# A change to a kernel

A Trainium2 kernel in raw Bass. Each change is traced through the code before it is run; then its result is given, and at the end why.

## The inputs

From the reference program:

~~~python
kernel_name = 'mk_macaron_d1_jaxref_r8_c6a4de'
~~~

The reference program's inputs, by name, type and shape:

~~~text
L0_attn_x: float32 [8, 1024, 128]
L0_attn_Wq: float32 [128, 128]
L0_attn_Wk: float32 [128, 128]
L0_attn_Wv: float32 [128, 128]
L0_attn_Wo: float32 [128, 128]
L0_attn_bo: float32 [128]
L0_ffn_Wg: float32 [8, 128, 512]
L0_ffn_Wu: float32 [8, 128, 512]
L0_ffn_Wd: float32 [8, 512, 128]
~~~

## The kernel

This version passes the check below. Parts that the changes do not touch are left out, as marked.

~~~python
from collections import defaultdict
from contextlib import ExitStack
import concourse.bass as bass
from concourse import mybir
P = 128
F32 = mybir.dt.float32
F16 = mybir.dt.float16
I32 = mybir.dt.int32
ALU = mybir.AluOpType
ACT = mybir.ActivationFunctionType
AX = mybir.AxisListType
LN_EPS = 1e-5
ATT_EPS = 1e-5
HEADS = 16
W_EXP = 4
H_EXP = 2 * (7 + W_EXP + 1) - 15
EXP_MASK = 0x7F800000
LAG = 4
PACE = 12
ATT_STEP = 104
NORM_LEAD = 16
def macaron_program(nc, x_d, wq_d, wk_d, wv_d, wo_d, bo_d, wg_d, wu_d, wd_d, out_d):
    B, L, E = x_d.shape
    X, _, FF = wg_d.shape
    D = E // HEADS
    T = 512
    TT = T // P
    BB = L // T
    NB = B * BB
    SL = FF // P
    NC = X * SL
    NP = 4
    assert E == P and BB == 2 and FF % P == 0 and L % T == 0 and X % NP == 0
    order = [(1, 0), (1, 1), (1, 2), (1, 3), (2, 0), (1, 4), (2, 1), (1, 5), (2, 2), (1, 6), (1, 7)]
    order += [(2, b) for b in range(3, B)]
    segs = [(f, b * BB + j) for f, b in order for j in range(BB)]
    seg_of = {fb: s for s, fb in enumerate(segs)}
    NS = len(segs)
    NU = NS * NC
    assert B == 8 and len(seg_of) == 2 * NB
    pe_at, act_at, dve_at, pool_at, sp_at = (defaultdict(list) for _ in range(5))
    held = {}
    def take(t, kind, i, units=2):
        while any(t + k in held for k in range(units)):
            t += 1
        held.update({t + k: (kind, i) for k in range(units)})
        pe_at[t].append((kind, i))
        return t
    for s, (f, blk) in enumerate(segs):
        at = NC * s - NORM_LEAD
        if s:
            dve_at[at].append(("stats", s))
            dve_at[at + 1].append(("aggr", s))
            pool_at[at + 1].append(("rstd", s))
            dve_at[at + 3].append(("shift", s))
            for t in range(TT):
                act_at[at + 4 + t].append(("norm", TT * s + t))
            t = take(at + 10, "norm_T", s)
            act_at[t + 1].append(("xn_hi", s))
            dve_at[t + 1].append(("xn_lo", s))
        t = take(NC * (s + 1) + LAG + 1, "out_T", s)
        dve_at[t + 1].append(("resid", s))
        if f == 2:
            sp_at[t + 2].append(("out", s))
    for i, w in enumerate("qkvo"):
        t = take(12 + 12 * i, "watt_T", i)
        act_at[t + 1].append(("watt_copy", i))
        if w != "o":
            dve_at[t + 2].append(("watt_max", i))
            t = take(t + 4, "watt_spread", i)
            dve_at[t + 1].append(("watt_scale", i))
            act_at[t + 3].append(("watt_hi", i))
            dve_at[t + 4].append(("watt_lo", i))
    first = NC * BB + LAG + 5
    exp_at = []
    for b in range(B):
        at = first + ATT_STEP * b
        assert at >= NC * (seg_of[1, b * BB + BB - 1] + 1) + LAG + 4
        t = at
        for j in range(BB):
            a, u = b * BB + j, at + 4 * j
            dve_at[u].append(("att_stats", a))
            dve_at[u + 1].append(("att_aggr", a))
            pool_at[u + 1].append(("att_rstd", a))
            dve_at[u + 3].append(("att_shift", a))
            for i in range(TT):
                act_at[u + 4 + i].append(("att_norm", TT * a + i))
            pool_at[u + 9].append(("x_bias", a))
            t = take(max(t, u + 10), "att_T", a)
            act_at[t + 1].append(("xa_hi", a))
            dve_at[t + 1].append(("xa_lo", a))
            t += 3
        for j in range(BB):
            a = b * BB + j
            t = take(t, "proj_k", a)
            act_at[t + 1].append(("k_evac", a))
            t = take(t + 2, "proj_q", a)
            act_at[t + 1].append(("q_evac", a))
            t += 2
        for j in range(BB):
            t = take(t, "proj_v", b * BB + j)
            act_at[t + 1].append(("v_evac", b * BB + j))
            t += 2
        act_at[t].append(("exp", b))
        exp_at.append(t)
        for j in range(BB):
            a = b * BB + j
            dve_at[t + 2 + j].append(("phi_k", a))
            dve_at[t + 4 + j].append(("phi_q", a))
            dve_at[t + 6 + 2 * j].append(("z_scan", a))
            pool_at[t + 7 + 2 * j].append(("q_z", a))
            u = take(t + 10 + 2 * j, "den", a)
            act_at[u + 1].append(("den_evac", a))
        sp_at[t + 4].append(("store_k", b))
        sp_at[t + 6].append(("store_q", b))
        t0 = t + 11
        for d in range(D):
            r, t = b * D + d, t0 + PACE * d
            sp_at[max(t - PACE, t0 - 4)].append(("k_rep", r))
            sp_at[max(t - PACE, t0 - 4)].append(("q_rep", r))
            pool_at[t].append(("k_v", r))
            dve_at[t + 2].append(("kv_scan", BB * r))
            dve_at[t + 4].append(("kv_scan", BB * r + 1))
            dve_at[t + 6].append(("q_state", r))
            if d:
                pool_at[t + 7].append(("num_add", r))
            dve_at[t + 8].append(("recip", r))
        t = t0 + PACE * D - 2
        for j in range(BB):
            a = b * BB + j
            dve_at[t + j].append(("att_out", a))
            u = take(t + 3 + j, "wo", a)
            dve_at[u + 1].append(("att_resid", a))
        assert u + 1 <= NC * seg_of[2, b * BB] - NORM_LEAD
    for x in range(1, X):
        for w, lead in (("g", -1), ("u", 0), ("d", 5)):
            act_at[SL * (x - 1) + lead].append(("w" + w + "_hi", x))
            dve_at[SL * (x - 1) + lead + 1].append(("w" + w + "_lo", x))
    FIRST, LAST = -1, NU + LAG + 8
    down_in = defaultdict(list)
    later = {}
    for n in range(NU):
        later[n + LAG] = n + LAG + (n % NC == 0)
    for t in exp_at:
        later.update({t - 2: t + 1, t - 1: t + 1, t: t + 2})
    for n in range(NU):
        down_in[max(later[n + LAG], max(down_in, default=0))].append(n)
    consumer = {"norm_T": "xn_lo", "out_T": "resid", "att_T": "xa_lo", "proj_k": "k_evac", "proj_q": "q_evac",
                "proj_v": "v_evac", "den": "den_evac", "wo": "att_resid", "watt_T": "watt_copy",
                "watt_spread": "watt_scale", "spread": "w_scale"}
    turns = [("norm_T", 0), ("spread", 0), ("spread", 1), ("spread", 2)]
    turns += [held[t] for t in sorted(held) if held.get(t - 1) != held[t]]
    turn = {use: i for i, use in enumerate(turns)}
    with ExitStack() as ctx:
        def sb(name, shape, dt=F32):
            return ctx.enter_context(nc.sbuf_tensor(name, shape, dt))
        wg_hi, wg_lo = sb("wg_hi", [P, NC * P], F16), sb("wg_lo", [P, NC * P], F16)
        wu_hi, wu_lo = sb("wu_hi", [P, NC * P], F16), sb("wu_lo", [P, NC * P], F16)
        wd_hi, wd_lo = sb("wd_hi", [P, NC * P], F16), sb("wd_lo", [P, NC * P], F16)
        x_tok = sb("x_tok", [P, NB * TT, E])
        n_raw = NC * P
        NR = 3
        names = [("k_act", L), ("k_lin", L), ("q_act", L), ("q_lin", L), ("v_T", L), ("rden", L), ("num", L),
                 ("k_rep", NR * L), ("q_rep", NR * L), ("kv", NR * L)]
        arena = sb("arena", [P, max(3 * n_raw, sum(n for _, n in names))])
        raw_g, raw_u, raw_d = (arena[:, i * n_raw:(i + 1) * n_raw] for i in range(3))
        part, at = {}, 0
        for name, n in names:
            part[name] = arena[:, at:at + n]
            at += n
        ka, kl, qa, ql = part["k_act"], part["k_lin"], part["q_act"], part["q_lin"]
        v_T, rden, num = part["v_T"], part["rden"], part["num"]
        def ring(name, i):
            return part[name][:, i % NR * L:(i % NR + 1) * L]
        silu_sb = sb("silu_sb", [P, 3, T])
        NH = 8
        h_hi, h_lo = sb("h_hi", [P, NH, T], F16), sb("h_lo", [P, NH, T], F16)
        NX = 3
        xn_hi, xn_lo = sb("xn_hi", [P, NX, T], F16), sb("xn_lo", [P, NX, T], F16)
        down_sb = sb("down_sb", [P, T])
        xn_tok = sb("xn_tok", [P, 4, T])
        xa_hi, xa_lo = sb("xa_hi", [P, BB, T], F16), sb("xa_lo", [P, BB, T], F16)
        stats = sb("stats", [P, 4, TT, 6])
        mean_var = sb("mean_var", [P, 4, TT, 2])
        var_eps, rstd = sb("var_eps", [P, 4, TT]), sb("rstd", [P, 4, TT])
        shift = sb("shift", [P, 4, TT])
# ... lines 187 to 192 left out
        watt_lo = [sb(f"w{w}_lo", [P, P], F16) for w in "qkv"]
# ... lines 194 to 197 left out
        def col(i):
            return scal[:, i:i + 1]
        amax_row, amax_all, pow2, scale, unscale = ([col(6 * k + i) for i in range(6)] for k in range(5))
        h_scale, gu_unscale, out_scale = col(30), col(31), col(32)
        G, U, DN, Q, K, V = range(6)
        psum = [ctx.enter_context(nc.psum_tensor(f"bank{i}", [P, T], F32)) for i in range(8)]
        NG, NUP = 3, 3
        gate_ps, up_ps, down_ps, misc_ps = psum[0:3], psum[3:6], psum[6], psum[7]
        rep_d = nc.dram_tensor("rep_scratch", (B, 2, P, L), F32, kind="Internal").ap()
        sems = {}
        def sem(name):
            if name not in sems:
                sems[name] = ctx.enter_context(nc.semaphore(name))
            return sems[name]
        x_rows = x_d.rearrange("b l e -> (b l) e")
        out_rows = out_d.rearrange("b l e -> (b l) e")
        def block_rows(rows, blk):
            return rows[blk * T:(blk + 1) * T, :].rearrange("(t p) e -> p t e", p=P)
        def x_block(blk):
            return x_tok[:, blk * TT:(blk + 1) * TT, :]
        def x_flat(blk):
            return x_block(blk).rearrange("p t e -> p (t e)")
        def cols(j, n=T):
            return slice(j * n, (j + 1) * n)
        def added(r):
            return BB * (r // D * (D - 1) + r % D)
        block = ctx.enter_context(nc.Block())
        @block.sync
        def _(sp):
            def load_x(blk):
                sp.dma_start(x_block(blk), block_rows(x_rows, blk)).then_inc(sem(f"x_in{blk}"), 16)
            load_x(0)
            step = n_raw // NP
# ... lines 231 to 240 left out
            for i, src in enumerate((wq_d, wk_d, wv_d, wo_d)):
                sp.dma_start(watt_raw[i][:, :], src).then_inc(sem(f"watt_in{i}"), 16)
            sp.dma_start(bo_all[:, :], bo_d.rearrange("(a e) -> a e", a=1).to_broadcast([P, E])).then_inc(sem("bo_in"), 16)
            for blk in range(2, NB):
                load_x(blk)
            for n in range(FIRST, LAST):
                for kind, i in sp_at[n]:
                    if kind == "store_k":
                        sp.wait_ge(sem("phi_k"), BB * (i + 1))
                        sp.dma_start(rep_d[i, 0, :, :], ka).then_inc(sem("store_k"), 16)
                    elif kind == "store_q":
                        sp.wait_ge(sem("phi_q"), BB * (i + 1))
                        sp.dma_start(rep_d[i, 1, :, :], qa).then_inc(sem("store_q"), 16)
                    elif kind == "k_rep":
                        b, d = divmod(i, D)
                        sp.wait_ge(sem("store_k"), 16 * (b + 1))
                        if i >= NR:
                            sp.wait_ge(sem("k_v"), BB * (i - NR + 1))
                        src = rep_d[b, 0, :, :].rearrange("(h d) t -> h d t", d=D)[:, d:d + 1, :]
                        sp.dma_start(ring("k_rep", i), src.to_broadcast([HEADS, D, L])).then_inc(sem(f"k_rep{i % NR}"), 16)
                    elif kind == "q_rep":
                        b, d = divmod(i, D)
                        sp.wait_ge(sem("store_q"), 16 * (b + 1))
                        if i >= NR:
                            sp.wait_ge(sem("q_state"), i - NR + 1)
                        src = rep_d[b, 1, :, :].rearrange("(h d) t -> h d t", d=D)[:, d:d + 1, :]
                        sp.dma_start(ring("q_rep", i), src.to_broadcast([HEADS, D, L])).then_inc(sem(f"q_rep{i % NR}"), 16)
                    elif kind == "out":
                        blk = segs[i][1]
                        sp.wait_ge(sem("resid"), i + 1)
                        sp.dma_start(block_rows(out_rows, blk), x_block(blk)).then_inc(sem("out"), 16)
            sp.wait_ge(sem("out"), 16 * NB)
        @block.tensor
        def _(pe):
            def take_turn(kind, i):
                before = turn[kind, i] - 1
                if before >= 0:
                    was, k = turns[before]
                    pe.wait_ge(sem(consumer[was]), k + 1)
            def spread(i):
                pe.wait_ge(sem("w_diag"), i + 1)
                take_turn("spread", i)
                pe.matmul(misc_ps[:, 0:P], ones[:, :], max_diag[:, :], start=True, stop=True).then_inc(sem("spread"), 1)
            def norm_T(s):
                pe.wait_ge(sem("norm"), TT * (s + 1))
                take_turn("norm_T", s)
                for t in range(TT):
                    made = pe.transpose(misc_ps[:, cols(t, P)], xn_tok[:, s % 2, cols(t, P)], ident[:, :])
                made.then_inc(sem("norm_T"), 1)
            def gate(n):
                s, c = divmod(n, NC)
                i, bank = s % NX, gate_ps[n % NG]
                if c == 0:
                    pe.wait_ge(sem("xn_lo"), s + 1)
                if s == 0 and c % SL == 0:
                    pe.wait_ge(sem("wg_lo"), c // SL + 1)
                if n >= NG:
                    pe.wait_ge(sem("silu"), n - NG + 1)
                pe.matmul(bank[:, :], wg_hi[:, cols(c, P)], xn_hi[:, i, :], start=True, stop=False)
                pe.matmul(bank[:, :], wg_hi[:, cols(c, P)], xn_lo[:, i, :], start=False, stop=False)
                pe.matmul(bank[:, :], wg_lo[:, cols(c, P)], xn_hi[:, i, :], start=False, stop=True).then_inc(sem("gate"), 1)
            def up(n):
                s, c = divmod(n, NC)
                i, bank = s % NX, up_ps[n % NUP]
                if s == 0 and c % SL == 0:
                    pe.wait_ge(sem("wu_lo"), c // SL + 1)
                if n >= NUP:
                    pe.wait_ge(sem("h_lo"), n - NUP + 1)
                pe.matmul(bank[:, :], wu_hi[:, cols(c, P)], xn_hi[:, i, :], start=True, stop=False)
                pe.matmul(bank[:, :], wu_hi[:, cols(c, P)], xn_lo[:, i, :], start=False, stop=False)
                pe.matmul(bank[:, :], wu_lo[:, cols(c, P)], xn_hi[:, i, :], start=False, stop=True).then_inc(sem("up"), 1)
            def down(n):
                s, c = divmod(n, NC)
                i = n % NH
                pe.wait_ge(sem("h_lo"), n + 1)
                if s == 0 and c % SL == 0:
                    pe.wait_ge(sem("wd_lo"), c // SL + 1)
                if c == 0 and s:
                    pe.wait_ge(sem("down_evac"), s)
                pe.matmul(down_ps[:, :], wd_lo[:, cols(c, P)], h_hi[:, i, :], start=c == 0, stop=False)
                pe.matmul(down_ps[:, :], wd_hi[:, cols(c, P)], h_hi[:, i, :], start=False, stop=False)
                pe.matmul(down_ps[:, :], wd_hi[:, cols(c, P)], h_lo[:, i, :], start=False, stop=c == NC - 1
                          ).then_inc(sem("down"), 1)
            def project(w, j):
                pe.matmul(misc_ps[:, :], watt_hi[w][:, :], xa_hi[:, j, :], start=True, stop=False)
                pe.matmul(misc_ps[:, :], watt_hi[w][:, :], xa_lo[:, j, :], start=False, stop=False)
                return pe.matmul(misc_ps[:, :], watt_lo[w][:, :], xa_hi[:, j, :], start=False, stop=True)
# ... lines 328 to 350 left out
                        made.then_inc(sem("out_T"), 1)
                    elif kind == "att_T":
                        pe.wait_ge(sem("att_norm"), TT * (i + 1))
# ... lines 354 to 356 left out
                        made.then_inc(sem("att_T"), 1)
                    elif kind == "proj_k":
                        pe.wait_ge(sem("xa_lo"), i + 1)
                        pe.wait_ge(sem("watt_lo"), 2)
# ... lines 361 to 363 left out
                        pe.wait_ge(sem("watt_lo"), 1)
# ... lines 365 to 367 left out
                        pe.wait_ge(sem("watt_lo"), 3)
                        take_turn(kind, i)
                        project(2, i % BB).then_inc(sem("proj_v"), 1)
                    elif kind == "den":
                        pe.wait_ge(sem("q_z"), i + 1)
                        take_turn(kind, i)
                        pe.matmul(misc_ps[:, :], head_ones[:, :], ql[:, cols(i % BB)], start=True, stop=True
                                  ).then_inc(sem("den"), 1)
                    elif kind == "wo":
                        pe.wait_ge(sem("att_out"), i + 1)
# ... lines 378 to 382 left out
                        made.then_inc(sem("wo"), 1)
# ... lines 384 to 386 left out
                        pe.transpose(misc_ps[:, 0:P], watt_raw[i][:, :], ident[:, :]).then_inc(sem("watt_T"), 1)
# ... lines 388 to 391 left out
                                  ).then_inc(sem("watt_spread"), 1)
        @block.scalar
        def _(act):
            def norm(blk, t, k, out):
                act.activation(xn_tok[:, k, cols(t, P)], x_tok[:, blk * TT + t, :], ACT.Identity,
                               bias=shift[:, k, t:t + 1], scale=rstd[:, k, t:t + 1]).then_inc(sem(out), 1)
            def xn_high(s):
                act.wait_ge(sem("norm_T"), s + 1)
                if s >= NX:
                    act.wait_ge(sem("up"), NC * (s - NX + 1))
                act.activation(xn_hi[:, s % NX, :], misc_ps[:, :], ACT.Copy).then_inc(sem("xn_hi"), 1)
            def weight_high(w, hi, raw, k, x):
                if x == 0:
                    act.wait_ge(sem("w_scale"), k + 1)
                act.activation(hi[:, cols(x, FF)], raw[:, cols(x, FF)], ACT.Copy, scale=scale[k]).then_inc(sem(f"w{w}_hi"), 1)
            def silu(n):
                act.wait_ge(sem("gate"), n + 1)
                if n >= 3:
                    act.wait_ge(sem("h"), n - 2)
                act.activation(silu_sb[:, n % 3, :], gate_ps[n % NG][:, :], ACT.Silu, scale=unscale[G]).then_inc(sem("silu"), 1)
            def high(n):
                act.wait_ge(sem("h"), n + 1)
                if n >= NH:
                    act.wait_ge(sem("down"), n - NH + 1)
                act.activation(h_hi[:, n % NH, :], up_ps[n % NUP][:, :], ACT.Copy).then_inc(sem("h_hi"), 1)
            def down_evac(s):
                act.wait_ge(sem("down"), NC * (s + 1))
                if s:
                    act.wait_ge(sem("out_T"), s)
                else:
                    act.wait_ge(sem("out_scale"), 1)
                act.activation(down_sb[:, :], down_ps[:, :], ACT.Copy, scale=out_scale).then_inc(sem("down_evac"), 1)
            act.wait_ge(sem("pool_half"), 1)
            act.activation(warm[:, :], minus_half[:, :], ACT.Silu)
            act.wait_ge(sem("shift"), 1)
            for t in range(TT):
                norm(0, t, 0, "norm")
# ... lines 429 to 431 left out
            for n in range(FIRST, LAST):
# ... lines 433 to 440 left out
                for kind, i in act_at[n]:
# ... lines 442 to 447 left out
                    elif kind == "norm":
                        k, t = divmod(i, TT)
                        act.wait_ge(sem("shift"), k + 1)
                        norm(segs[k][1], t, k % 2, "norm")
                    elif kind == "xn_hi":
                        xn_high(i)
                    elif kind == "att_norm":
                        a, t = divmod(i, TT)
                        act.wait_ge(sem("att_shift"), a + 1)
                        norm(a, t, 2 + a % 2, "att_norm")
                    elif kind == "xa_hi":
                        act.wait_ge(sem("att_T"), i + 1)
                        if i >= BB:
                            act.wait_ge(sem("proj_v"), i - BB + 1)
                        act.activation(xa_hi[:, i % BB, :], misc_ps[:, :], ACT.Copy).then_inc(sem("xa_hi"), 1)
                    elif kind == "k_evac":
                        b, j = divmod(i, BB)
                        act.wait_ge(sem("proj_k"), i + 1)
                        if b:
                            act.wait_ge(sem("store_k"), 16 * b)
                            act.wait_ge(sem("z_scan"), BB * b)
                            act.wait_ge(sem("q_z"), BB * b)
                        act.activation(ka[:, cols(j)], misc_ps[:, :], ACT.Copy, scale=unscale[K])
                        act.activation(kl[:, cols(j)], misc_ps[:, :], ACT.Relu, scale=unscale[K]).then_inc(sem("k_evac"), 1)
                    elif kind == "q_evac":
                        b, j = divmod(i, BB)
                        act.wait_ge(sem("proj_q"), i + 1)
                        if b:
                            act.wait_ge(sem("store_q"), 16 * b)
                            act.wait_ge(sem("den"), BB * b)
                        act.activation(qa[:, cols(j)], misc_ps[:, :], ACT.Copy, scale=unscale[Q])
                        act.activation(ql[:, cols(j)], misc_ps[:, :], ACT.Relu, scale=unscale[Q]).then_inc(sem("q_evac"), 1)
                    elif kind == "v_evac":
                        b, j = divmod(i, BB)
                        act.wait_ge(sem("proj_v"), i + 1)
                        if b:
                            act.wait_ge(sem("k_v"), BB * D * b)
                        act.activation(v_T[:, cols(j)], misc_ps[:, :], ACT.Copy, scale=unscale[V]
                                       ).then_inc(sem("v_evac"), 1)
                    elif kind == "exp":
                        act.wait_ge(sem("k_evac"), BB * (i + 1))
                        act.activation(ka[:, :], ka[:, :], ACT.Exp).then_inc(sem("exp_k"), 1)
                        act.wait_ge(sem("q_evac"), BB * (i + 1))
                        act.activation(qa[:, :], qa[:, :], ACT.Exp).then_inc(sem("exp_q"), 1)
                    elif kind == "den_evac":
                        b, j = divmod(i, BB)
                        act.wait_ge(sem("den"), i + 1)
                        if b:
                            act.wait_ge(sem("att_out"), BB * b)
                        act.activation(rden[:, cols(j)], misc_ps[:, :], ACT.Copy, bias=ATT_EPS
                                       ).then_inc(sem("den_evac"), 1)
                    elif kind == "watt_copy":
                        act.wait_ge(sem("watt_T"), i + 1)
                        act.activation(watt_t[i][:, :], misc_ps[:, 0:P], ACT.Copy).then_inc(sem("watt_copy"), 1)
                    elif kind == "watt_hi":
                        act.wait_ge(sem("watt_scale"), i + 1)
                        act.activation(watt_hi[i][:, :], watt_t[i][:, :], ACT.Copy, scale=scale[Q + i]
                                       ).then_inc(sem("watt_hi"), 1)
        @block.vector
        def _(dve):
            def norm_stats(blk, k, out):
                for t in range(TT):
                    made = dve.bn_stats(stats[:, k, t, :], x_tok[:, blk * TT + t, :])
                made.then_inc(sem(out), 1)
            def norm_aggr(k, done, value, out):
                dve.wait_ge(sem(done), value)
                for t in range(TT):
                    made = dve.bn_aggr(mean_var[:, k, t, :], stats[:, k, t, :])
                made.then_inc(sem("mean_var"), 1)
                chain["mean_var"] += 1
                dve.wait_ge(sem("mean_var"), chain["mean_var"])
                dve.tensor_scalar(var_eps[:, k, :], mean_var[:, k, :, 1], LN_EPS, None, ALU.add).then_inc(sem(out), 1)
            def norm_shift(k, done, value, out):
                dve.wait_ge(sem(done), value)
                dve.scalar_tensor_tensor(shift[:, k, :], mean_var[:, k, :, 0], -1.0, rstd[:, k, :], ALU.mult, ALU.mult
                                         ).then_inc(sem(out), 1)
            def xn_low(s):
                dve.wait_ge(sem("xn_hi"), s + 1)
                dve.tensor_tensor(xn_lo[:, s % NX, :], misc_ps[:, :], xn_hi[:, s % NX, :], ALU.subtract
                                  ).then_inc(sem("xn_lo"), 1)
            def piece_max(w, raw, k, i):
                dve.wait_ge(sem(f"w{w}_in{i}"), 16)
                step = n_raw // NP
                dve.tensor_reduce(amax_part[:, k, i:i + 1], raw[:, cols(i, step)], AX.X, ALU.max,
                                  apply_absolute_value=True).then_inc(sem(f"w{w}_max"), 1)
            def whole_max(w, k):
                dve.wait_ge(sem(f"w{w}_max"), NP)
                dve.tensor_reduce(amax_row[k], amax_part[:, k, :], AX.X, ALU.max).then_inc(sem("w_row"), 1)
            def diagonal(k):
                dve.wait_ge(sem("w_row"), k + 1)
                if k:
                    dve.wait_ge(sem("spread"), k)
                dve.tensor_scalar(max_diag[:, :], ident[:, :], amax_row[k], None, ALU.mult).then_inc(sem("w_diag"), 1)
            def take_scale(k, out):
                made = dve.tensor_reduce(amax_all[k], misc_ps[:, 0:P], AX.X, ALU.max)
                made.then_inc(sem("scale_step"), 1)
                chain["scale"] += 1
                dve.wait_ge(sem("scale_step"), chain["scale"])
                dve.tensor_scalar(pow2[k].bitcast(I32), amax_all[k].bitcast(I32), EXP_MASK, None, ALU.bitwise_and
                                  ).then_inc(sem("scale_step"), 1)
                chain["scale"] += 1
                dve.wait_ge(sem("scale_step"), chain["scale"])
                dve.tensor_scalar(unscale[k], pow2[k], 2.0 ** -60, 2.0 ** -W_EXP, ALU.max, ALU.mult
                                  ).then_inc(sem("scale_step"), 1)
# ... lines 552 to 554 left out
            def weight_scale(k):
                dve.wait_ge(sem("spread"), k + 1)
                take_scale(k, "w_scale")
            def weight_low(w, hi, lo, raw, k, x):
                dve.wait_ge(sem(f"w{w}_hi"), x + 1)
                dve.scalar_tensor_tensor(lo[:, cols(x, FF)], raw[:, cols(x, FF)], scale[k], hi[:, cols(x, FF)],
                                         ALU.mult, ALU.subtract).then_inc(sem(f"w{w}_lo"), 1)
            def h(n):
                dve.wait_ge(sem("silu"), n + 1)
                dve.wait_ge(sem("up"), n + 1)
                dve.scalar_tensor_tensor(up_ps[n % NUP][:, :], silu_sb[:, n % 3, :], h_scale, up_ps[n % NUP][:, :],
                                         ALU.mult, ALU.mult).then_inc(sem("h"), 1)
            def low(n):
                dve.wait_ge(sem("h_hi"), n + 1)
                dve.tensor_tensor(h_lo[:, n % NH, :], up_ps[n % NUP][:, :], h_hi[:, n % NH, :], ALU.subtract
                                  ).then_inc(sem("h_lo"), 1)
# ... lines 571 to 601 left out
            for n in range(FIRST, LAST):
# ... lines 603 to 612 left out
                for kind, i in dve_at[n]:
# ... lines 614 to 619 left out
                    elif kind == "stats":
# ... lines 621 to 623 left out
                        else:
                            dve.wait_ge(sem("att_resid"), blk + 1)
                        norm_stats(blk, i % 2, "stats")
                    elif kind == "aggr":
# ... lines 628 to 632 left out
                    elif kind == "resid":
                        blk = segs[i][1]
                        dve.wait_ge(sem("out_T"), i + 1)
                        dve.tensor_tensor(x_flat(blk), misc_ps[:, :], x_flat(blk), ALU.add
                                          ).then_inc(sem("resid"), 1)
                    elif kind == "att_stats":
                        dve.wait_ge(sem("resid"), seg_of[1, i] + 1)
                        norm_stats(i, 2 + i % 2, "att_stats")
                    elif kind == "att_aggr":
# ... lines 642 to 644 left out
                    elif kind == "xa_lo":
                        dve.wait_ge(sem("xa_hi"), i + 1)
                        dve.tensor_tensor(xa_lo[:, i % BB, :], misc_ps[:, :], xa_hi[:, i % BB, :], ALU.subtract
                                          ).then_inc(sem("xa_lo"), 1)
                    elif kind == "phi_k":
                        dve.wait_ge(sem("exp_k"), i // BB + 1)
                        j = i % BB
                        dve.scalar_tensor_tensor(ka[:, cols(j)], ka[:, cols(j)], 1.0, kl[:, cols(j)], ALU.min, ALU.add
                                                 ).then_inc(sem("phi_k"), 1)
                    elif kind == "phi_q":
                        dve.wait_ge(sem("exp_q"), i // BB + 1)
                        j = i % BB
                        dve.scalar_tensor_tensor(qa[:, cols(j)], qa[:, cols(j)], 1.0, ql[:, cols(j)], ALU.min, ALU.add
                                                 ).then_inc(sem("phi_q"), 1)
                    elif kind == "z_scan":
                        j = i % BB
                        dve.wait_ge(sem("phi_k"), i + 1)
                        if j:
                            dve.wait_ge(sem("z_scan"), i)
                        first = kl[:, j * T - 1:j * T] if j else 0.0
                        dve.tensor_tensor_scan(kl[:, cols(j)], ka[:, cols(j)], ka[:, cols(j)], first, ALU.add, ALU.bypass
                                               ).then_inc(sem("z_scan"), 1)
                    elif kind == "kv_scan":
                        r, j = divmod(i, BB)
                        buf = ring("kv", r)
                        dve.wait_ge(sem("k_v"), i + 1)
                        if j:
                            dve.wait_ge(sem("kv_scan"), i)
                        first = buf[:, j * T - 1:j * T] if j else 0.0
                        dve.tensor_tensor_scan(buf[:, cols(j)], buf[:, cols(j)], buf[:, cols(j)], first, ALU.add, ALU.bypass
                                               ).then_inc(sem("kv_scan"), 1)
                    elif kind == "q_state":
                        b, d = divmod(i, D)
                        dve.wait_ge(sem("kv_scan"), BB * (i + 1))
                        dve.wait_ge(sem(f"q_rep{i % NR}"), 16 * (i // NR + 1))
                        if d == 0 and b:
                            dve.wait_ge(sem("wo"), BB * b)
                        dve.tensor_tensor(ring("kv", i) if d else num, ring("q_rep", i), ring("kv", i), ALU.mult
                                          ).then_inc(sem("q_state"), 1)
                    elif kind == "recip":
                        b, d = divmod(i, D)
                        dve.wait_ge(sem("den_evac"), BB * b + d // TT + 1)
                        dve.reciprocal(rden[:, cols(d, P)], rden[:, cols(d, P)]).then_inc(sem("recip"), 1)
                    elif kind == "att_out":
                        b, j = divmod(i, BB)
                        dve.wait_ge(sem("num_add"), added(b * D + D - 1) - BB + j + 1)
                        dve.wait_ge(sem("recip"), D * b + TT * (j + 1))
                        dve.tensor_tensor(num[:, cols(j)], num[:, cols(j)], rden[:, cols(j)], ALU.mult
                                          ).then_inc(sem("att_out"), 1)
                    elif kind == "att_resid":
                        dve.wait_ge(sem("wo"), i + 1)
                        dve.wait_ge(sem("x_bias"), i + 1)
                        dve.tensor_tensor(x_flat(i), misc_ps[:, :], x_flat(i), ALU.add).then_inc(sem("att_resid"), 1)
                    elif kind == "watt_max":
                        dve.wait_ge(sem("watt_copy"), i + 1)
# ... lines 700 to 702 left out
                        if i:
                            dve.wait_ge(sem("watt_spread"), i)
                        else:
                            dve.wait_ge(sem("spread"), 3)
                        dve.tensor_scalar(max_diag[:, :], ident[:, :], amax_row[Q + i], None, ALU.mult
                                          ).then_inc(sem("watt_diag"), 1)
                    elif kind == "watt_scale":
                        dve.wait_ge(sem("watt_spread"), i + 1)
                        take_scale(Q + i, "watt_scale")
                    elif kind == "watt_lo":
                        dve.wait_ge(sem("watt_hi"), i + 1)
                        dve.scalar_tensor_tensor(watt_lo[i][:, :], watt_t[i][:, :], scale[Q + i], watt_hi[i][:, :],
                                                 ALU.mult, ALU.subtract).then_inc(sem("watt_lo"), 1)
                if 0 <= n - 1 < NU:
                    low(n - 1)
        @block.gpsimd
        def _(pool):
            def row_pow(k, done, value, out):
                pool.wait_ge(sem(done), value)
                pool.tensor_tensor(rstd[:, k, :], var_eps[:, k, :], minus_half[:, :], ALU.pow).then_inc(sem(out), 1)
            pool.memset(ident[:, :], 0.0).then_inc(sem("pool_zero"), 1)
            pool.memset(head_ones[:, :], 1.0).then_inc(sem("pool_one"), 1)
            pool.memset(ones[:, :], 1.0)
            pool.memset(minus_half[:, :], -0.5).then_inc(sem("pool_half"), 1)
            pool.wait_ge(sem("pool_zero"), 1)
            pool.affine_select(out=ident[:, :], in_=ident[:, :], compare_op=ALU.not_equal, fill=1.0,
                               base=0, pattern=[[-1, P]], channel_multiplier=1)
            by_head = head_ones[:, :].rearrange("p (h d) -> p h d", d=D)
            pool.wait_ge(sem("pool_one"), 1)
            pool.affine_select(out=by_head, in_=by_head, compare_op=ALU.is_ge, fill=0.0,
                               base=0, pattern=[[-D, HEADS], [0, D]], channel_multiplier=1).then_inc(sem("pool_one"), 1)
            pool.wait_ge(sem("pool_one"), 2)
            pool.affine_select(out=by_head, in_=by_head, compare_op=ALU.is_ge, fill=0.0,
                               base=D - 1, pattern=[[D, HEADS], [0, D]], channel_multiplier=-1).then_inc(sem("pool_const"), 1)
            row_pow(0, "var_eps", 1, "rstd")
            for n in range(FIRST, LAST):
                for kind, i in pool_at[n]:
# ... lines 740 to 743 left out
                    elif kind == "x_bias":
                        if i == 0:
                            pool.wait_ge(sem("bo_in"), 16)
                        pool.wait_ge(sem("att_norm"), TT * (i + 1))
                        bias = bo_all[:, :].rearrange("p (a e) -> p a e", a=1).to_broadcast([P, TT, E])
                        pool.tensor_tensor(x_block(i), x_block(i), bias, ALU.add).then_inc(sem("x_bias"), 1)
                    elif kind == "q_z":
                        j = i % BB
                        pool.wait_ge(sem("z_scan"), i + 1)
                        pool.wait_ge(sem("phi_q"), i + 1)
                        pool.tensor_tensor(ql[:, cols(j)], qa[:, cols(j)], kl[:, cols(j)], ALU.mult).then_inc(sem("q_z"), 1)
                    elif kind == "k_v":
                        b, d = divmod(i, D)
                        pool.wait_ge(sem(f"k_rep{i % NR}"), 16 * (i // NR + 1))
                        pool.wait_ge(sem("v_evac"), BB * (b + 1))
                        if i >= NR:
                            pool.wait_ge(sem("q_state"), i - NR + 1)
                            if (i - NR) % D:
                                pool.wait_ge(sem("num_add"), added(i - NR))
                        for j in range(BB):
                            pool.tensor_tensor(ring("kv", i)[:, cols(j)], ring("k_rep", i)[:, cols(j)], v_T[:, cols(j)],
                                               ALU.mult).then_inc(sem("k_v"), 1)
                    elif kind == "num_add":
                        pool.wait_ge(sem("q_state"), i + 1)
                        if i % D > 1:
                            pool.wait_ge(sem("num_add"), added(i - 1))
                        for j in range(BB):
                            pool.tensor_tensor(num[:, cols(j)], num[:, cols(j)], ring("kv", i)[:, cols(j)], ALU.add
                                               ).then_inc(sem("num_add"), 1)
_INS = ['L0_attn_x', 'L0_attn_Wq', 'L0_attn_Wk', 'L0_attn_Wv', 'L0_attn_Wo', 'L0_attn_bo',
        'L0_ffn_Wg', 'L0_ffn_Wu', 'L0_ffn_Wd']
def kernel(**inputs):
    import numpy as _np
    import concourse.bacc as _bacc
    from concourse import mybir as _mybir
    from concourse.bass_utils import run_bass_kernel_spmd as _run
    nc = _bacc.Bacc("TRN2", target_bir_lowering=False, num_devices=1)
    arrays, args = {}, []
    for name in _INS:
        a = _np.ascontiguousarray(inputs[name])
        arrays[f"in_{name}"] = a
        args.append(nc.dram_tensor(f"in_{name}", a.shape, _mybir.dt.from_np(a.dtype), kind="ExternalInput").ap())
    shape = inputs['L0_attn_x'].shape
    out = nc.dram_tensor("out_0", shape, _mybir.dt.float32, kind="ExternalOutput").ap()
# ... lines 788 to 791 left out
~~~

## The check

Each version is built for the chip and then run in the instruction-level simulator with its race detector on. The run must end, and the outputs must be finite and agree with the reference within bounds. A version can fail by a data race, a semaphore race, a deadlock, NaN or inf, wrong values, a read of memory that it has not written, or a refusal by the build. The simulator fills memory that was never written with NaN and refuses most reads of bytes that still belong to an earlier tile.

## Change 1, to the kernel above

~~~diff
--- before.py
+++ after.py
@@ -16,9 +16,10 @@
 H_EXP = 2 * (7 + W_EXP + 1) - 15
 EXP_MASK = 0x7F800000
 LAG = 4
-PACE = 12
-ATT_STEP = 104
-NORM_LEAD = 16
+PACE = 11
+ATT_STEP = 100
+NORM_LEAD = 18
+SPARE = 680
 def macaron_program(nc, x_d, wq_d, wk_d, wv_d, wo_d, bo_d, wg_d, wu_d, wd_d, out_d):
     B, L, E = x_d.shape
     X, _, FF = wg_d.shape
@@ -39,103 +40,143 @@
     NU = NS * NC
     assert B == 8 and len(seg_of) == 2 * NB
     pe_at, act_at, dve_at, pool_at, sp_at = (defaultdict(list) for _ in range(5))
-    held = {}
-    def take(t, kind, i, units=2):
-        while any(t + k in held for k in range(units)):
+    load, pair, held = defaultdict(int), {}, {}
+    def room(t, n):
+        share = {t: min(n, SPARE - load[t])}
+        if share[t] < min(n, 192):
+            return None
+        while sum(share.values()) < n:
             t += 1
-        held.update({t + k: (kind, i) for k in range(units)})
+            share[t] = min(n - sum(share.values()), SPARE)
+            if load[t] + share[t] > SPARE:
+                return None
+        return share
+    def vector(t, kind, i, n, two=False):
+        while True:
+            share = room(t, n)
+            if share and not (two and any(pair.get(u) == "pool" for u in share)):
+                break
+            t += 1
+        for u, part in share.items():
+            load[u] += part
+            if two:
+                pair[u] = "dve"
+        dve_at[t].append((kind, i))
+        end = max(share)
+        return end + (SPARE - load[end] < 192)
+    def gpsimd(t, kind, i, units):
+        while any(t + k in pair for k in range(units)):
+            t += 1
+        pair.update({t + k: "pool" for k in range(units)})
+        pool_at[t].append((kind, i))
+        return t + units
+    def take(t, kind, i, then=None):
+        while t in held or t + 1 in held or (then and room(t + 1, T + 64) is None):
+            t += 1
+        held[t] = held[t + 1] = (kind, i)
         pe_at[t].append((kind, i))
+        if then:
+            vector(t + 1, then, i, T + 64)
         return t
+    def layer_norm(t, i, of, transpose, hi, lo):
+        t = vector(t, of + "stats", i, SPARE)
+        t = vector(t, of + "aggr", i, SPARE // 2)
+        pool_at[t].append((of + "rstd", i))
+        t = vector(t + 2, of + "shift", i, 64)
+        for j in range(TT):
+            act_at[t + j].append((of + "norm", TT * i + j))
+        t = take(t + TT + 1, transpose, i, lo)
+        act_at[t + 1].append((hi, i))
+        return t
+    for x in range(1, X):
+        for w, lead in (("g", -1), ("u", 0), ("d", 5)):
+            act_at[SL * (x - 1) + lead].append(("w" + w + "_hi", x))
+            t = SL * (x - 1) + lead + 1
+            load[t] += SPARE
+            dve_at[t].append(("w" + w + "_lo", x))
+    def blocks_of(b):
+        return range(b * BB, (b + 1) * BB)
     for s, (f, blk) in enumerate(segs):
-        at = NC * s - NORM_LEAD
         if s:
-            dve_at[at].append(("stats", s))
-            dve_at[at + 1].append(("aggr", s))
-            pool_at[at + 1].append(("rstd", s))
-            dve_at[at + 3].append(("shift", s))
-            for t in range(TT):
-                act_at[at + 4 + t].append(("norm", TT * s + t))
-            t = take(at + 10, "norm_T", s)
-            act_at[t + 1].append(("xn_hi", s))
-            dve_at[t + 1].append(("xn_lo", s))
-        t = take(NC * (s + 1) + LAG + 1, "out_T", s)
-        dve_at[t + 1].append(("resid", s))
+            layer_norm(NC * s - NORM_LEAD, s, "", "norm_T", "xn_hi", "xn_lo")
+        t = take(NC * (s + 1) + LAG + 1, "out_T", s, "resid")
         if f == 2:
             sp_at[t + 2].append(("out", s))
+    t = NC
     for i, w in enumerate("qkvo"):
-        t = take(12 + 12 * i, "watt_T", i)
+        t = take(t + 2, "watt_T", i)
         act_at[t + 1].append(("watt_copy", i))
         if w != "o":
-            dve_at[t + 2].append(("watt_max", i))
-            t = take(t + 4, "watt_spread", i)
-            dve_at[t + 1].append(("watt_scale", i))
+            t = vector(t + 2, "watt_max", i, SPARE)
+            t = take(t + 1, "watt_spread", i, "watt_scale")
             act_at[t + 3].append(("watt_hi", i))
-            dve_at[t + 4].append(("watt_lo", i))
-    first = NC * BB + LAG + 5
-    exp_at = []
-    for b in range(B):
-        at = first + ATT_STEP * b
+            vector(t + 4, "watt_lo", i, 256)
+    def att_head(b, at):
         assert at >= NC * (seg_of[1, b * BB + BB - 1] + 1) + LAG + 4
         t = at
-        for j in range(BB):
-            a, u = b * BB + j, at + 4 * j
-            dve_at[u].append(("att_stats", a))
-            dve_at[u + 1].append(("att_aggr", a))
-            pool_at[u + 1].append(("att_rstd", a))
-            dve_at[u + 3].append(("att_shift", a))
-            for i in range(TT):
-                act_at[u + 4 + i].append(("att_norm", TT * a + i))
-            pool_at[u + 9].append(("x_bias", a))
-            t = take(max(t, u + 10), "att_T", a)
-            act_at[t + 1].append(("xa_hi", a))
-            dve_at[t + 1].append(("xa_lo", a))
-            t += 3
-        for j in range(BB):
-            a = b * BB + j
+        for j, a in enumerate(blocks_of(b)):
+            t = layer_norm(max(at + 4 * j, t - 8), a, "att_", "att_T", "xa_hi", "xa_lo")
+            gpsimd(t, "x_bias", a, 1)
+        t += 3
+        for a in blocks_of(b):
             t = take(t, "proj_k", a)
             act_at[t + 1].append(("k_evac", a))
             t = take(t + 2, "proj_q", a)
             act_at[t + 1].append(("q_evac", a))
             t += 2
-        for j in range(BB):
-            t = take(t, "proj_v", b * BB + j)
-            act_at[t + 1].append(("v_evac", b * BB + j))
+        for a in blocks_of(b):
+            t = take(t, "proj_v", a)
+            act_at[t + 1].append(("v_evac", a))
             t += 2
         act_at[t].append(("exp", b))
-        exp_at.append(t)
-        for j in range(BB):
-            a = b * BB + j
-            dve_at[t + 2 + j].append(("phi_k", a))
-            dve_at[t + 4 + j].append(("phi_q", a))
-            dve_at[t + 6 + 2 * j].append(("z_scan", a))
-            pool_at[t + 7 + 2 * j].append(("q_z", a))
-            u = take(t + 10 + 2 * j, "den", a)
-            act_at[u + 1].append(("den_evac", a))
-        sp_at[t + 4].append(("store_k", b))
-        sp_at[t + 6].append(("store_q", b))
-        t0 = t + 11
+        for k in range(1, 4):
+            load[t + k] = SPARE
+        return t
+    def att_rounds(b, t):
+        t += 4
+        for a in blocks_of(b):
+            t = vector(t, "phi_k", a, T + 64, True)
+        sp_at[t].append(("store_k", b))
+        for a in blocks_of(b):
+            t = vector(t, "phi_q", a, T + 64, True)
+        sp_at[t].append(("store_q", b))
+        begin = u = t + 2
+        for a in blocks_of(b):
+            t = vector(t, "z_scan", a, 2 * T + 64, True)
+            z = gpsimd(t, "q_z", a, 1)
+            recip = take(z + 2, "den", a) + 3
+            act_at[recip - 2].append(("den_evac", a))
         for d in range(D):
-            r, t = b * D + d, t0 + PACE * d
-            sp_at[max(t - PACE, t0 - 4)].append(("k_rep", r))
-            sp_at[max(t - PACE, t0 - 4)].append(("q_rep", r))
-            pool_at[t].append(("k_v", r))
-            dve_at[t + 2].append(("kv_scan", BB * r))
-            dve_at[t + 4].append(("kv_scan", BB * r + 1))
-            dve_at[t + 6].append(("q_state", r))
-            if d:
-                pool_at[t + 7].append(("num_add", r))
-            dve_at[t + 8].append(("recip", r))
-        t = t0 + PACE * D - 2
-        for j in range(BB):
-            a = b * BB + j
-            dve_at[t + j].append(("att_out", a))
-            u = take(t + 3 + j, "wo", a)
-            dve_at[u + 1].append(("att_resid", a))
-        assert u + 1 <= NC * seg_of[2, b * BB] - NORM_LEAD
-    for x in range(1, X):
-        for w, lead in (("g", -1), ("u", 0), ("d", 5)):
-            act_at[SL * (x - 1) + lead].append(("w" + w + "_hi", x))
-            dve_at[SL * (x - 1) + lead + 1].append(("w" + w + "_lo", x))
+            r = b * D + d
+            u = max(u, begin + PACE * d)
+            n = 2 + (d > 1)
+            u = gpsimd(u, "k_v", r, n)
+            if d > 1:
+                pool_at[u - n].insert(-1, ("num_add", r - 1))
+            sp_at[u - 6].append(("k_rep", r))
+            sp_at[u - 6].append(("q_rep", r))
+            t = u
+            for j in range(BB):
+                t = vector(t, "kv_scan", BB * r + j, 2 * T + 64, True)
+            for j in range(BB):
+                t = vector(t, "q_state", BB * r + j, T + 64, True)
+            u = t
+        u = gpsimd(u, "num_add", r, 2)
+        for i in range(D):
+            recip = vector(recip, "recip", b * D + i, 7 * P)
+        t = max(u + 1, recip)
+        for a in blocks_of(b):
+            t = vector(t, "att_out", a, T + 64, True)
+        for a in blocks_of(b):
+            t = take(t + 1, "wo", a, "att_resid")
+        assert t + 2 <= NC * seg_of[2, b * BB] - NORM_LEAD
+        return t
+    exp_at = []
+    for b in range(B + 1):
+        if b < B:
+            exp_at.append(att_head(b, NC * BB + LAG + 5 + ATT_STEP * b))
+        if b:
+            att_rounds(b - 1, exp_at[b - 1])
     FIRST, LAST = -1, NU + LAG + 8
     down_in = defaultdict(list)
     later = {}
@@ -262,7 +303,7 @@
                         b, d = divmod(i, D)
                         sp.wait_ge(sem("store_q"), 16 * (b + 1))
                         if i >= NR:
-                            sp.wait_ge(sem("q_state"), i - NR + 1)
+                            sp.wait_ge(sem("q_state"), BB * (i - NR + 1))
                         src = rep_d[b, 1, :, :].rearrange("(h d) t -> h d t", d=D)[:, d:d + 1, :]
                         sp.dma_start(ring("q_rep", i), src.to_broadcast([HEADS, D, L])).then_inc(sem(f"q_rep{i % NR}"), 16)
                     elif kind == "out":
@@ -674,12 +715,15 @@
                         dve.tensor_tensor_scan(buf[:, cols(j)], buf[:, cols(j)], buf[:, cols(j)], first, ALU.add, ALU.bypass
                                                ).then_inc(sem("kv_scan"), 1)
                     elif kind == "q_state":
-                        b, d = divmod(i, D)
-                        dve.wait_ge(sem("kv_scan"), BB * (i + 1))
-                        dve.wait_ge(sem(f"q_rep{i % NR}"), 16 * (i // NR + 1))
+                        r, j = divmod(i, BB)
+                        b, d = divmod(r, D)
+                        dve.wait_ge(sem("kv_scan"), BB * (r + 1))
+                        if j == 0:
+                            dve.wait_ge(sem(f"q_rep{r % NR}"), 16 * (r // NR + 1))
                         if d == 0 and b:
-                            dve.wait_ge(sem("wo"), BB * b)
-                        dve.tensor_tensor(ring("kv", i) if d else num, ring("q_rep", i), ring("kv", i), ALU.mult
+                            dve.wait_ge(sem("wo"), BB * (b - 1) + j + 1)
+                        state = ring("kv", r)[:, cols(j)]
+                        dve.tensor_tensor(state if d else num[:, cols(j)], ring("q_rep", r)[:, cols(j)], state, ALU.mult
                                           ).then_inc(sem("q_state"), 1)
                     elif kind == "recip":
                         b, d = divmod(i, D)
@@ -757,17 +801,17 @@
                         pool.wait_ge(sem(f"k_rep{i % NR}"), 16 * (i // NR + 1))
                         pool.wait_ge(sem("v_evac"), BB * (b + 1))
                         if i >= NR:
-                            pool.wait_ge(sem("q_state"), i - NR + 1)
+                            pool.wait_ge(sem("q_state"), BB * (i - NR + 1))
                             if (i - NR) % D:
                                 pool.wait_ge(sem("num_add"), added(i - NR))
                         for j in range(BB):
                             pool.tensor_tensor(ring("kv", i)[:, cols(j)], ring("k_rep", i)[:, cols(j)], v_T[:, cols(j)],
                                                ALU.mult).then_inc(sem("k_v"), 1)
                     elif kind == "num_add":
-                        pool.wait_ge(sem("q_state"), i + 1)
                         if i % D > 1:
                             pool.wait_ge(sem("num_add"), added(i - 1))
                         for j in range(BB):
+                            pool.wait_ge(sem("q_state"), BB * i + j + 1)
                             pool.tensor_tensor(num[:, cols(j)], num[:, cols(j)], ring("kv", i)[:, cols(j)], ALU.add
                                                ).then_inc(sem("num_add"), 1)
 _INS = ['L0_attn_x', 'L0_attn_Wq', 'L0_attn_Wk', 'L0_attn_Wv', 'L0_attn_Wo', 'L0_attn_bo',
~~~

### Trace

**Step 1. Hunks in order.**
- Constants: `PACE` 12→11, `ATT_STEP` 104→100, `NORM_LEAD` 16→18, new `SPARE = 680`.
- Scheduler: `room`, `vector`, `gpsimd`, `take`, `layer_norm`, `att_head` and `att_rounds` replace fixed offsets. They set the order of every engine's list, the turns on `misc_ps`, and the place of `k_v`, `num_add`, `recip`, `k_rep`.
- SP `q_rep`: the `q_state` wait is counted in halves.
- DVE `q_state`: split into two column halves; per-half `wo` wait.
- Pool `k_v` and `num_add`: `q_state` counts in halves; `num_add` waits per half.

**Step 2. Are the new counts consistent?** `q_state` increments twice per round, so round r is complete at 2(r+1). `k_v` and `q_rep` wait `BB * (i - NR + 1)`: for r=3 that is 2, round 0 complete. `num_add` for r=1 waits 3, then 4; round 0 wrote `num` at 1 and 2. For d=0 of batch 1, half j waits `wo` ≥ j+1, so `num[j]` has been read by PE. `q_rep` is waited at j=0 only, and the second half follows on the same queue. The counts close.

**Step 3. Does a `misc_ps` consumer sit after its producer?** `take` accepts t only when `room(t + 1, T + 64)` succeeds, and `vector` then starts at t+1. `take_turn` still waits for the previous consumer. This closes for the printed kinds.

**Step 4. Which NC?** Asserts fix it. For b=7, `segs` gives 21 for (1,7,1): 22NC+8 ≤ 2NC+709, so NC ≤ 35. The old version's end assert needs about 28NC ≥ 894. X is a multiple of 4, so NC=32. Base DVE load per 32 units, by residue: 6: 576 (`resid`), 14: 680 (`stats`), 15: 340, 17: 64, 23: 576 (`xn_lo`).

**Step 5. Batch 0, by hand.** Head at 73. `att_T` lands at 81 and 88, projections 91 to 97, `proj_v` at 99 and 103 (101 is held by `out_T`), exp at 105. Units 106–108 are filled. `phi_k` takes 109 and 111–112, `phi_q` 112–113 and 113–114; `store_q` is at 114 and begin is 116. `z_scan` takes 114–115 and 117–118, `q_z` 116 and 119, so the first `k_v` is at 120. `k_rep` goes to 122−6=116, after `store_q` at 114. SP order closes here.

**Step 6. Batch 0, later rounds.** `k_v` starts: 120, 127, 138, 149, 160, 171. Head 1 was placed beforehand (stats at 173, 177–178; `x_bias` pool units 184 and 186; `xa_lo` at 185 and 187), which pushes round 5's second `q_state` to 188. Then `k_v` starts at 189 and 197. Batch 1's `proj_v` is at 199 and 201, so `v_evac` is at 200 and 202, waiting `k_v` ≥ 16. The last `k_v` at 197 precedes it. This closes by three units.
Round 7's `q_state` must skip 204–206 (filled for exp 203) and runs 207–209; `num_add` holds 210–211, `att_out` 213 and 214, `att_resid` 217 and 219.

**Step 7. Batch 1's start.** exp is 203, so phi asks from 207. 207 and 208 are full, 209 would spill into pool unit 210, 213–215 are loaded. `phi_k` lands at 212 and 216, `phi_q` at 218 and 220. begin = 223, while the head was at 173. `z_scan` 221–222 and 224–225, `q_z` 223 and 226, first `k_v` 227.

**Step 8. Batch 2's head, placed before those rounds.** At 273: stats 273–274, aggr 274, shift 276, `att_T` 281; second: stats 277, aggr 278, shift 280, `att_T` 285. `x_bias` holds pool units 281 and 285. `proj_k` 288, `proj_q` 290, `proj_k` 295 (292 collides with `out_T` at 293), `proj_q` 297, `proj_v` 299 and 301. So `v_evac` is in ACT's list at 300 and 302, exp at 303, units 304–306 filled.

**Step 9. Batch 1's rounds against that.** `k_v` starts 227, 236, 245, 256, 267. Round 4: the first `kv_scan` takes 274–276; the second cannot use 276 (277 full), 278 (279 holds 576), 280 (281 is pool), so 283–284; `q_state` 287 and 288. Round 5: `k_v` at 289, scans to 296, `q_state` to 298. Round 6: `k_v` at 299–301; `kv_scan` meets 302 full, 303 spilling into 304 full, so starts at 307; `q_state` 310–312. Round 7, r=15: `num_add` 14 and `k_v` 15 at pool unit 313.

**Step 10. Does ACT wait on something behind itself?** `v_evac` for i=4 has b=2 and runs `act.wait_ge(sem("k_v"), BB * D * b)`, that is 32. `k_v` reaches 32 only after r=15. ACT sits at unit 300 until then; the Trainium skill's PSUM page says ScalarE, VectorE and GpSimd queues are strict FIFO. Pool's r=15 comes after `num_add` 14 (`insert(-1, ...)`), which waits `q_state` ≥ 29, a DVE entry at unit 310. DVE reaches 310 only through `h(n)` of the units between, each waiting `silu` ≥ n+1 from ACT. The ACT loop's `silu` calls are in omitted lines, but `silu(n)` itself waits `h` ≥ n−2, so ACT cannot have run ten units of silu ahead of DVE. The cycle is ACT `v_evac` → Pool `k_v` 15 → DVE `q_state` 14 → DVE `h` → ACT `silu`.

**Step 11. Is the slip an arithmetic accident?** With no slip at all, r=15 is due at 223+77=300, level with `v_evac`. Round 4 ending at 289 already leaves rounds 5 and 6 some 8 units each, so r=15 cannot come before about 305. The old fixed placing had k_v 7 at exp+95 with `v_evac` near exp+100.

**Step 12. Remaining places.** `recip` starts two units after `den_evac` and ends near 159 in batch 0. `den_evac` waits `att_out` of the earlier batch, later than but separate from the fault. The end assert for batch 0: 218+2 ≤ 238 holds. take_scale is partly left out and unaltered.

**Step 13. Weighing.** Data ordering by semaphore holds, so no race or wrong value is indicated. The wait order is the weak point: batch 2's `v_evac` stands ahead of batch 1's last `k_v`, and the pipeline closes a cycle on every schedule. The forecast is a hang, with some doubt left for hand arithmetic over the greedy placement.

Verdict before the run: it deadlocks (chance of passing: 25 in 100).

### Result

The version failed with a data race.

~~~text
RaceCondition: Single-core race (core 0)
WRITE(x_tok) without proper synchronization with prior op READ(x_tok) which is Activation instruction #463, but this WRITE is only synchronized with Activation instructions through #460.
Prior Instruction I-15084 : ACT Activation wait:S[att_shift]>=3 out=[dt.float32@xn_tok_set+1408:[[2048, 128], [1, 128]]] in=[dt.float32@x_tok_set+1408:[[8192, 128], [1, 128]], dt.float32@shift_set+11:[[16, 128], [1, 1]], dt.float32@rstd_set+11:[[16, 128], [1, 1]], 0] func=ActivationFunctionType.Identity  update:S[att_norm]++1
Current Instruction I-28104 :  PL TensorTensor wait:S[att_norm]>=12 out=[dt.float32@x_tok_set+1024:[[8192, 128], [1, 512]]] in=[dt.float32@x_tok_set+1024:[[8192, 128], [1, 512]], dt.float32@bo_all_set:[[128, 128], [0, 4], [1, 128]]] op=AluOpType.add  update:S[x_bias]++1
~~~

## Trying a fix

Pool's `x_bias` for block 2 waits `att_norm` >= 12, yet ACT's last norm of that block (shift+11, x_tok+1408) is unfinished. The new placement puts block 2's shift at 178, norms 178-181; block 3's start, `max(at + 4 * j, t - 8)`, gives stats 177-178, aggr 178, shift 180. ACT's order is 2.0, 2.1, 2.2, 3.0, 2.3, so count 12 is 3.0; `att_T` shares the slip. Norms must stay in block order; holding only their units moves little else. Step 10's cycle lies behind: `v_evac` at 300, `k_v` 15 at 313. A second `v_T` buffer removes that wait from the current batch. The gap filling also lets a batch's `k_v`, `den` or `k_rep` precede what they need; lower bounds close this.

~~~diff
--- before.py
+++ after.py
@@ -42,4 +42,5 @@
     pe_at, act_at, dve_at, pool_at, sp_at = (defaultdict(list) for _ in range(5))
     load, pair, held = defaultdict(int), {}, {}
+    normed = defaultdict(int)
     def room(t, n):
         share = {t: min(n, SPARE - load[t])}
@@ -83,5 +84,6 @@
         t = vector(t, of + "aggr", i, SPARE // 2)
         pool_at[t].append((of + "rstd", i))
-        t = vector(t + 2, of + "shift", i, 64)
+        t = max(vector(t + 2, of + "shift", i, 64), normed[of])
+        normed[of] = t + TT - 1
         for j in range(TT):
             act_at[t + j].append((of + "norm", TT * i + j))
@@ -133,5 +135,5 @@
             load[t + k] = SPARE
         return t
-    def att_rounds(b, t):
+    def att_rounds(b, t, done):
         t += 4
         for a in blocks_of(b):
@@ -141,9 +143,10 @@
             t = vector(t, "phi_q", a, T + 64, True)
         sp_at[t].append(("store_q", b))
-        begin = u = t + 2
+        begin = t + 2
+        u = max(begin, done - 3)
         for a in blocks_of(b):
             t = vector(t, "z_scan", a, 2 * T + 64, True)
             z = gpsimd(t, "q_z", a, 1)
-            recip = take(z + 2, "den", a) + 3
+            recip = take(max(z + 2, done), "den", a) + 3
             act_at[recip - 2].append(("den_evac", a))
         for d in range(D):
@@ -154,6 +157,6 @@
             if d > 1:
                 pool_at[u - n].insert(-1, ("num_add", r - 1))
-            sp_at[u - 6].append(("k_rep", r))
-            sp_at[u - 6].append(("q_rep", r))
+            sp_at[max(u - 6, begin - 2)].append(("k_rep", r))
+            sp_at[max(u - 6, begin - 2)].append(("q_rep", r))
             t = u
             for j in range(BB):
@@ -173,9 +176,10 @@
         return t
     exp_at = []
+    done = 0
     for b in range(B + 1):
         if b < B:
             exp_at.append(att_head(b, NC * BB + LAG + 5 + ATT_STEP * b))
         if b:
-            att_rounds(b - 1, exp_at[b - 1])
+            done = att_rounds(b - 1, exp_at[b - 1], done)
     FIRST, LAST = -1, NU + LAG + 8
     down_in = defaultdict(list)
@@ -202,5 +206,5 @@
         n_raw = NC * P
         NR = 3
-        names = [("k_act", L), ("k_lin", L), ("q_act", L), ("q_lin", L), ("v_T", L), ("rden", L), ("num", L),
+        names = [("k_act", L), ("k_lin", L), ("q_act", L), ("q_lin", L), ("v_T", 2 * L), ("rden", L), ("num", L),
                  ("k_rep", NR * L), ("q_rep", NR * L), ("kv", NR * L)]
         arena = sb("arena", [P, max(3 * n_raw, sum(n for _, n in names))])
@@ -522,7 +526,7 @@
                         b, j = divmod(i, BB)
                         act.wait_ge(sem("proj_v"), i + 1)
-                        if b:
-                            act.wait_ge(sem("k_v"), BB * D * b)
-                        act.activation(v_T[:, cols(j)], misc_ps[:, :], ACT.Copy, scale=unscale[V]
+                        if b > 1:
+                            act.wait_ge(sem("k_v"), BB * D * (b - 1))
+                        act.activation(v_T[:, cols(b % 2 * BB + j)], misc_ps[:, :], ACT.Copy, scale=unscale[V]
                                        ).then_inc(sem("v_evac"), 1)
                     elif kind == "exp":
@@ -806,5 +810,6 @@
                                 pool.wait_ge(sem("num_add"), added(i - NR))
                         for j in range(BB):
-                            pool.tensor_tensor(ring("kv", i)[:, cols(j)], ring("k_rep", i)[:, cols(j)], v_T[:, cols(j)],
+                            pool.tensor_tensor(ring("kv", i)[:, cols(j)], ring("k_rep", i)[:, cols(j)],
+                                               v_T[:, cols(b % 2 * BB + j)],
                                                ALU.mult).then_inc(sem("k_v"), 1)
                     elif kind == "num_add":
~~~

Block 3's norms now start at 181 behind 2.3, so count 12 covers block 2, and `att_T` stays at 186. Two halves of `v_T` let batch 2's values be stored while batch 1 is still read. The price is 4 KiB per partition, which the printed tiles leave room for. The main risk is the greedy placement in later batches: a lower bound may push the last `wo` past the assert, or another wait may cross units. Chance of passing: 60 in 100.

The patched version passed the check.

The pass agrees with the norm order that the printed code gives: block 3's norms start at unit 181, where block 2's last norm stands ahead in ACT's list. It was not run on a chip. Whether the larger `v_T` fits also depends on left-out allocations; the build accepted it. No run showed step 10's cycle, which leans on left-out `silu` placement, and none tested the `v_T` hunks or lower bounds alone. The text before the patch gives no unit at which `k_v`, `den` or `k_rep` precedes what it needs, so the lower bounds rest on reading the scheduler, not on a shown fault.

## Why change 1 failed

The rule comes from the code and the message: where each producer increments the semaphore itself, as the norms do here, a wait for a count by itself proves that a given producer finished only if that producer's increment must be among those that make up the count. Before the change, `u = at + 4 * j` with norms at `u + 4 + i` gave each batch's two blocks adjoining runs of four units, so `TT * (i + 1)` always meant block i's last norm. A chip is exposed too: nothing orders the late read before the add, and the Trainium skill's architecture page says that engines synchronise only through semaphores.

The trace in hindsight. Step 6 went wrong by omission: it gave the stats units and the `x_bias` units 184 and 186, but never derived the ACT units in `act_at[t + j]`. Its own figures lead to shifts two units apart for four norms each. Step 2 tested only the waits that the diff altered, and step 13's claims that data ordering holds and that no race is indicated are false: they had no check of `att_norm` behind them.

The cycle of steps 9 and 10, near unit 300, lies after the race in the schedule. Its placement can be recounted from the printed scheduler, and no run showed it: the first run stopped at the race, and the patched version had already moved the `v_evac` wait back by one batch. Its end therefore neither confirms nor refutes that forecast.

To carry over. When fixed offsets become a greedy placement, list the producing engine's actual issue order for neighbouring blocks that share one counting semaphore, and check that all of block i's increments still lie within the first `TT * (i + 1)`.
